# Move the high-part multiply of the Q/K split from VectorE to GpSimd in the attention phase

A Trainium2 kernel in raw Bass, reviewed for correctness before it was run.

## The reference

~~~python
import numpy as np
import jax
import jax.numpy as jnp
def _softmax(x, axis=-1):
    return jax.nn.softmax(x, axis=axis)
def _gelu(x):
    return jax.nn.gelu(x, approximate=True)
def _silu(x):
    return jax.nn.silu(x)
def _sigmoid(x):
    return jax.nn.sigmoid(x)
def _layernorm(x, axis=-1, eps=1e-05):
    m = jnp.mean(x, axis=axis, keepdims=True)
    v = jnp.var(x, axis=axis, keepdims=True)
    return (x - m) / jnp.sqrt(v + eps)
def _scatter_add(tgt, idx, src, axis=0):
    return tgt.at[idx].add(src)
def _segment_sum(src, seg, n):
    return jax.ops.segment_sum(src, seg, n)
kernel_name = 'mk_xattn_ffn_d1_seqx_r8_dfa3d9'
def setup_inputs(seed: int=0):
    np.random.seed(seed)
    _w = jnp.asarray
    def _rec_inputs():
        import jax
        import jax.numpy as jnp
        _rk = jax.random.key(seed)
        x = -0.0002928 + 1 * jax.random.normal(jax.random.fold_in(_rk, 1), (8, 256, 128), jnp.float32)
        _lenS = 256 - jax.random.randint(jax.random.fold_in(_rk, 7), (8,), 0, max(1, 256 // 4) + 1, jnp.int32)
        _lenS2 = 256 - jax.random.randint(jax.random.fold_in(_rk, 8), (8,), 0, max(1, 256 // 4) + 1, jnp.int32)
        _ctx_1024P = jax.random.normal(jax.random.fold_in(_rk, 11), (8, 16, 128), jnp.float32)
        _ctx_1024c = jax.random.dirichlet(jax.random.fold_in(_rk, 511), 0.3 * jnp.ones((16,), jnp.float32), (8, 256))
        _ctx_1024t = jnp.einsum('bsk,bkd->bsd', _ctx_1024c, _ctx_1024P)
        _ctx_1024t = _ctx_1024t * jax.lax.rsqrt(jnp.mean(jnp.square(_ctx_1024t)) + 1e-12) * 0.953939
        ctx_1024 = -1.39393e-06 + 0.999914 * (_ctx_1024t + 0.3 * jax.random.normal(jax.random.fold_in(_rk, 611), (8, 256, 128), jnp.float32))
        _validS = jnp.arange(256)[None, :] < _lenS[:, None]
        _validS2 = jnp.arange(256)[None, :] < _lenS2[:, None]
        _causal = jnp.tril(jnp.ones((256, 256), dtype=bool))
        mask_BxSxS2_ik0 = jnp.where(jnp.broadcast_to(_validS2[:, None, :], (8, 256, 256)), 0, 1).astype(jnp.int32)
        return (x, ctx_1024, mask_BxSxS2_ik0)
    x, ctx_1024, mask_BxSxS2_ik0 = _rec_inputs()
    def _L0_xattn_setup():
        import jax, jax.numpy as jnp
        import numpy as np
        B, S, D, H = (2, 256, 128, 16)
        DK = D // H
        def _proj(x, w, b):
            y = jnp.einsum('bsd,ed->bse', x, w) + b
            return y.reshape(x.shape[0], -1, H, DK).transpose(0, 2, 1, 3)
        key = jax.random.key(seed)
        ks = jax.random.split(key, 12)
        scale = 1.0 / np.sqrt(D)
        inp = {'query': jax.random.normal(ks[0], (B, S, D), dtype=jnp.float32), 'key': jax.random.normal(ks[1], (B, S, D), dtype=jnp.float32), 'value': jax.random.normal(ks[2], (B, S, D), dtype=jnp.float32), 'mask': jnp.broadcast_to(jnp.tril(jnp.ones((S, S), dtype=jnp.int32)), (B, S, S)), 'wq': jax.random.normal(ks[3], (D, D), dtype=jnp.float32) * scale, 'bq': jnp.zeros((D,), dtype=jnp.float32), 'wk': jax.random.normal(ks[4], (D, D), dtype=jnp.float32) * scale, 'bk': jnp.zeros((D,), dtype=jnp.float32), 'wv': jax.random.normal(ks[5], (D, D), dtype=jnp.float32) * scale, 'bv': jnp.zeros((D,), dtype=jnp.float32), 'wo': jax.random.normal(ks[6], (D, D), dtype=jnp.float32) * scale, 'bo': jnp.zeros((D,), dtype=jnp.float32)}
        return inp
    _L0_xattn_all = _L0_xattn_setup()
    _L0_xattn_in = {k: v for k, v in _L0_xattn_all.items() if k in ('wq', 'bq', 'wk', 'bk', 'wv', 'bv', 'wo', 'bo')}
    del _L0_xattn_all
    def _L0_ffn_setup():
        import jax, jax.numpy as jnp
        import numpy as np
        B, T, C, E, H = (2, 256, 128, 4, 2730)
        key = jax.random.key(seed)
        ks = jax.random.split(key, 5)
        s = 0.02
        return {'x': jax.random.normal(ks[0], (B, T, C), dtype=jnp.float32), 'gate_w': jax.random.normal(ks[1], (E, C, H), dtype=jnp.float32) * s, 'gate_b': jnp.zeros((E, H), dtype=jnp.float32), 'up_w': jax.random.normal(ks[2], (E, C, H), dtype=jnp.float32) * s, 'up_b': jnp.zeros((E, H), dtype=jnp.float32), 'down_w': jax.random.normal(ks[3], (E, H, C), dtype=jnp.float32) * s, 'down_b': jnp.zeros((E, C), dtype=jnp.float32), 'router_w': jax.random.normal(ks[4], (C, E), dtype=jnp.float32) * s}
    _L0_ffn_all = _L0_ffn_setup()
    _L0_ffn_in = {k: v for k, v in _L0_ffn_all.items() if k in ('gate_w', 'gate_b', 'up_w', 'up_b', 'down_w', 'down_b', 'router_w')}
    del _L0_ffn_all
    return {'x': x, 'ctx_1024': ctx_1024, 'mask_BxSxS2_ik0': mask_BxSxS2_ik0, 'L0_xattn_wq': _L0_xattn_in['wq'], 'L0_xattn_bq': _L0_xattn_in['bq'], 'L0_xattn_wk': _L0_xattn_in['wk'], 'L0_xattn_bk': _L0_xattn_in['bk'], 'L0_xattn_wv': _L0_xattn_in['wv'], 'L0_xattn_bv': _L0_xattn_in['bv'], 'L0_xattn_wo': _L0_xattn_in['wo'], 'L0_xattn_bo': _L0_xattn_in['bo'], 'L0_ffn_gate_w': _L0_ffn_in['gate_w'], 'L0_ffn_gate_b': _L0_ffn_in['gate_b'], 'L0_ffn_up_w': _L0_ffn_in['up_w'], 'L0_ffn_up_b': _L0_ffn_in['up_b'], 'L0_ffn_down_w': _L0_ffn_in['down_w'], 'L0_ffn_down_b': _L0_ffn_in['down_b'], 'L0_ffn_router_w': _L0_ffn_in['router_w']}
def reference(x, ctx_1024, mask_BxSxS2_ik0, L0_xattn_wq, L0_xattn_bq, L0_xattn_wk, L0_xattn_bk, L0_xattn_wv, L0_xattn_bv, L0_xattn_wo, L0_xattn_bo, L0_ffn_gate_w, L0_ffn_gate_b, L0_ffn_up_w, L0_ffn_up_b, L0_ffn_down_w, L0_ffn_down_b, L0_ffn_router_w):
    import jax
    import jax.numpy as jnp
    def _L0_xattn_ref(query, key, value, mask, wq, bq, wk, bk, wv, bv, wo, bo):
        import jax, jax.numpy as jnp
        import numpy as np
        B, S, D, H = (2, 256, 128, 16)
        DK = D // H
        def _proj(x, w, b):
            y = jnp.einsum('bsd,ed->bse', x, w) + b
            return y.reshape(x.shape[0], -1, H, DK).transpose(0, 2, 1, 3)
        q = _proj(query, wq, bq)
        k = _proj(key, wk, bk)
        v = _proj(value, wv, bv)
        scores = jnp.einsum('bhqd,bhkd->bhqk', q, k) / jnp.sqrt(jnp.float32(DK))
        scores = jnp.where(mask[:, None, :, :] == 0, -jnp.inf, scores)
        p_attn = jax.nn.softmax(scores, axis=-1)
        x = jnp.einsum('bhqk,bhkd->bhqd', p_attn, v)
        x = x.transpose(0, 2, 1, 3).reshape(query.shape[0], -1, H * DK)
        return jnp.einsum('bsd,ed->bse', x, wo) + bo
    def _L0_ffn_ref(x, gate_w, gate_b, up_w, up_b, down_w, down_b, router_w):
        import jax, jax.numpy as jnp
        import numpy as np
        B, T, C, E, H = (2, 256, 128, 4, 2730)
        logits = jnp.einsum('btc,ce->bte', x, router_w)
        topk_vals, topk_idx = jax.lax.top_k(logits, 2)
        topk_weights = jax.nn.softmax(topk_vals, axis=-1)
        weights = jnp.sum(jax.nn.one_hot(topk_idx, E, dtype=x.dtype) * topk_weights[..., None], axis=-2)
        gate = jax.nn.silu(jnp.einsum('btc,ech->beth', x, gate_w) + gate_b[None, :, None, :])
        up = jnp.einsum('btc,ech->beth', x, up_w) + up_b[None, :, None, :]
        hidden = gate * up
        expert_out = jnp.einsum('beth,ehc->betc', hidden, down_w) + down_b[None, :, None, :]
        mixed = jnp.einsum('betc,bte->btc', expert_out, weights)
        return mixed
    x = x + _L0_xattn_ref(_layernorm(x, axis=-1), ctx_1024, ctx_1024, mask_BxSxS2_ik0, L0_xattn_wq, L0_xattn_bq, L0_xattn_wk, L0_xattn_bk, L0_xattn_wv, L0_xattn_bv, L0_xattn_wo, L0_xattn_bo)
    x = x + _L0_ffn_ref(_layernorm(x, axis=-1), L0_ffn_gate_w, L0_ffn_gate_b, L0_ffn_up_w, L0_ffn_up_b, L0_ffn_down_w, L0_ffn_down_b, L0_ffn_router_w)
    return x
_drawn_inputs = setup_inputs
def setup_inputs(seed=0):
    import zlib
    import numpy as np
    out = dict(_drawn_inputs(seed))
    spreads = {'L0_xattn_bq': (0.0, 0.287),
     'L0_xattn_bk': (0.0, 0.8),
     'L0_xattn_bv': (0.0, 0.1),
     'L0_xattn_bo': (0.0, 0.1),
     'L0_ffn_gate_b': (0.0, 0.8),
     'L0_ffn_up_b': (0.0, 0.8),
     'L0_ffn_down_b': (0.0, 0.1)}
    factors = {'L0_ffn_gate_w': 3.101, 'L0_ffn_up_w': 3.084, 'L0_ffn_down_w': 2.833}
    for name, (base, spread) in spreads.items():
        noise = np.random.default_rng([zlib.crc32(name.encode()), seed]).standard_normal(out[name].shape)
        drawn = base * np.exp(spread * noise) if base else spread * noise
        out[name] = jnp.asarray(drawn.astype(out[name].dtype))
    for name, factor in factors.items():
        out[name] = (out[name] * factor).astype(out[name].dtype)
    return out
~~~

## The kernel before

This version passed the check below.

Parts that the change does not touch are left out, as marked.

~~~python
from contextlib import ExitStack
import concourse.bass as bass
from concourse import mybir
from concourse.alu_op_type import AluOpType as ALU
ACT = mybir.ActivationFunctionType
AX = mybir.AxisListType
F32, F32R, BF16, I32 = mybir.dt.float32, mybir.dt.float32r, mybir.dt.bfloat16, mybir.dt.int32
P = 128
B, S, D = 8, 256, 128
HEADS, DK = 16, 8
QT = S // P
G = 4
HG = HEADS // G
UNITS = QT * G
TOK = B * S
TILES = TOK // P
E, H = 4, 2730
FULL = H // P
TAIL = H - FULL * P
CH = FULL + 1
WRING = 3
TN = 512
TT = TOK // TN
STEPS = CH * TT
LAG = 2
UP0 = 64
SCALE = float(DK) ** -0.5
NEG = -3e38
LEAST = -3e38
EPS = 1e-5
C_ID, C_LOQ, C_LOK, C_HEAD, C_GE, C_GT, C_N = 0, P, P + 1, P + 2, P + 6, P + 22, P + 38
TASKS = [("TX", 1, 0), ("QK0", 2, 0), ("QK1", 3, 0), ("OVT1", 3, 1), ("QK2", 4, 0), ("OT", 4, 1),
         ("QK3", 5, 0), ("WO", 5, 1), ("V", 6, 0), ("OVT0", 7, 1)]
FRONT = ["TX", "QK0", "QK1", "QK2", "QK3", "V"]
BACK = ["OVT1", "OT", "WO"]
def tasks_of(first, last):
    return [t for t in TASKS if not (first and t[0] in BACK) and not (last and t[0] in FRONT)]
def tasks_before(b, first):
    return len(FRONT) if first else len(TASKS) * b + len(FRONT) + len(tasks_of(True, False)) - len(TASKS)
def need(engine, sem, value):
    if not isinstance(value, int) or value > 0:
        engine.wait_ge(sem, value)
def program(nc, x, ctxT, mask, wts, bqk, bv, bo, consts, wfull, wtail, dbT, router, wscratch, out):
    ctx = ExitStack()
    with ctx:
        def sb(name, shape, dt=F32):
            return ctx.enter_context(nc.sbuf_tensor(name, shape, dt))
        def sem(name):
            return ctx.enter_context(nc.semaphore(name))
        cst = sb("cst", [P, C_N])
        ident = cst[:, C_ID:C_ID + P]
        w4 = sb("w4", [P, 4, P])
        wqk = sb("wqk", [P, 2, G, 4, 32])
# ... lines 54 to 66 left out
        maskb = [sb(f"maskb{s}", [P, QT, S], BF16) for s in range(2)]
        qkf = [sb(f"qkf{r}", [P, 2, S]) for r in range(2)]
        qkhi = [sb(f"qkhi{r}", [P, 2, S], F32R) for r in range(2)]
        qkpack = [sb(f"qkpack{s}", [P, G, 2, S], F32R) for s in range(2)]
        qhead = [sb(f"qhead{s}", [P, G, HG, S], F32R) for s in range(2)]
# ... lines 72 to 115 left out
        bank = [ctx.enter_context(nc.psum_tensor(f"bank{n}", [P, TN], F32)) for n in range(8)]
# ... lines 117 to 125 left out
        s_mb = sem("maskb_made")
        s_task, s_read = sem("task_done"), sem("task_read")
        s_qkf = sem("qk_copied")
        s_qkhi, s_pack, s_qh = sem("qk_high_rows_made"), sem("qk_packed"), sem("qhead_made")
        s_sc, s_top, s_nt = sem("scores_done"), sem("top_made"), sem("negtop_made")
        s_exp, s_pt = sem("probs_made"), sem("probs_transposed")
# ... lines 132 to 147 left out
        def batches(engine, core):
            core(0, 0, 0, True, False)
            with engine.Fori(0, (B - 2) // 2) as i:
                core(2 * i + 1, 1, i, False, False)
                core(2 * i + 2, 0, i + 1, False, False)
            core(B - 1, 1, (B - 1) // 2, False, True)
        def experts(engine, expert):
            expert(0, True)
            with engine.Fori(1, E) as e:
                expert(e, False)
        def chunks(engine, e, triple):
            triple(0, True)
            with engine.Fori(1, FULL // WRING) as i:
                triple(WRING * i, False)
        @block.sync
        def _(sp):
            sp.dma_start(x1[:, :, :], x.rearrange("(t p) c -> p t c", p=P)).then_inc(s_x, 16)
            sp.dma_start(cst[:, :], consts).then_inc(s_cst, 16)
            sp.dma_start(bqk_sb[:, :, :], bqk).then_inc(s_cst, 16)
            sp.dma_start(w4[:, :, :], wts).then_inc(s_w4, 16)
            sp.dma_start(bv_sb[:, :], bv.partition_broadcast(P)).then_inc(s_w4, 16)
            sp.dma_start(bo_sb[:, :], bo.partition_broadcast(P)).then_inc(s_w4, 16)
            def load_batch(b, slot):
                if not isinstance(b, int):
                    sp.wait_ge(s_task, tasks_before(b - 1, False))
                sp.dma_start(ctx_sb[slot][:, :], ctxT[:, bass.ds(b * S, S)]).then_inc(s_ctx[slot], 16)
                need(sp, s_mb, b - 1)
                sp.dma_start(mask_sb[slot][:, :, :],
                             mask[bass.ds(b * S, S), :].rearrange("(t p) k -> p t k", p=P)).then_inc(s_mask[slot], 16)
# ... lines 177 to 180 left out
            with sp.Fori(0, (B - 2) // 2) as i:
                load_batch(2 * i + 2, 0)
                load_batch(2 * i + 3, 1)
            def load_chunk(e, c, r, before):
                need(sp, s_w, before)
                sp.dma_start(wraw[r][:, :], wfull[bass.ds((e * FULL + c) * P, P), :]).then_inc(s_raw[r], 16)
            def load_tail(e):
                need(sp, s_w, CH * e)
                sp.dma_start(wtraw[:, :], wtail[bass.ds(e * P, P), :]).then_inc(s_rawt, 16)
            def load_expert(e, first, stored):
                def triple(c, head):
                    for r in range(WRING):
                        if head:
                            load_chunk(e, c + r, r, 0 if first else CH * (e - 1) + FULL - WRING + r + 1)
                        else:
                            load_chunk(e, c + r, r, CH * e + c + r - WRING + 1)
                    if head and stored:
                        sp.wait_ge(s_wTc, 1)
                        sp.dma_start(wscratch.rearrange("(r p) -> r p", p=P), mixwT[:, :]).then_inc(s_wst, 16)
                        sp.wait_ge(s_wst, 16)
                        sp.dma_start(mixb[:, :], wscratch.partition_broadcast(P)).then_inc(s_mixb, 16)
                chunks(sp, e, triple)
                load_tail(e)
            load_expert(0, True, True)
            with sp.Fori(1, E) as e:
                load_expert(e, False, False)
            for t in range(TT):
                sp.wait_ge(s_add, TT * E + t + 1)
                sp.dma_start(out[:, t * TN:(t + 1) * TN], acc[:, t, :]).then_inc(s_out, 16)
            sp.wait_ge(s_out, 16 * TT)
        @block.gpsimd
        def _(pool):
            for s in range(2):
                pool.memset(vaug[s][:, :, :, :], 0.0).then_inc(s_psetup, 1)
            pool.wait_ge(s_psetup, 2)
            for s in range(2):
                pool.memset(vaug[s][:, :, :, DK:DK + 1], 1.0).then_inc(s_psetup, 1)
            pool.memset(expo[:, :], -0.5).then_inc(s_psetup, 1)
            pool.memset(one[:, :], 1.0).then_inc(s_psetup, 1)
            for r in range(2):
                pool.memset(htail[r][:, :].bitcast(F32), 0.0).then_inc(s_psetup, 1)
            pool.wait_ge(s_psetup, 8)
            pool.wait_ge(s_var, 1)
            pool.tensor_tensor(rstd[:, :], mv[:, :, 1], expo[:, :], ALU.pow).then_inc(s_rstd, 1)
            def qheads(b, slot):
                for g in range(G):
                    if g == 0:
                        need(pool, s_sc, UNITS * (b - 1))
                    pool.wait_ge(s_qkhi, G * b + g + 1)
                    pool.tensor_tensor(qkpack[slot][:, g, :, :], qkf[g % 2][:, :, :], qkhi[g % 2][:, :, :].bitcast(F32),
                                       ALU.subtract).then_inc(s_pack, 1)
                    pool.wait_ge(s_pack, G * b + g + 1)
                    pool.tensor_tensor(qhead[slot][:, g, :, :],
                                       qkpack[slot][:, g, 0, :].bitcast(F32).unsqueeze(1).to_broadcast([P, HG, S]),
                                       cst[:, C_HEAD:C_HEAD + HG].unsqueeze(2).to_broadcast([P, HG, S]),
                                       ALU.mult).then_inc(s_qh, 1)
                    if g == 0:
                        pool.tensor_tensor(x1[:, bass.ds(QT * b, QT), :], x1[:, bass.ds(QT * b, QT), :],
                                           bo_sb[:, :].unsqueeze(1).to_broadcast([P, QT, P]), ALU.add).then_inc(s_xb, 1)
            pool.wait_ge(s_w4, 48)
            qheads(0, 0)
            qheads(1, 1)
            with pool.Fori(0, (B - 2) // 2) as i:
                qheads(2 * i + 2, 0)
                qheads(2 * i + 3, 1)
            pool.wait_ge(s_var2, 1)
            pool.tensor_tensor(rstd[:, :], mv[:, :, 1], expo[:, :], ALU.pow).then_inc(s_rstd2, 1)
            def split(raw, hi, lo, bias, count):
                w = hi.shape[-1]
                pool.tensor_tensor(hi[:, :], raw[:, 0:w], one[:, :].to_broadcast([P, w]), ALU.mult).then_inc(s_wh, 1)
                pool.tensor_copy(bias[:, :], raw[:, w:w + 2])
                pool.wait_ge(s_wh, count)
                pool.tensor_tensor(lo[:, :], raw[:, 0:w], hi[:, :].bitcast(F32), ALU.subtract).then_inc(s_w, 1)
            def add_shares(e):
                for t in range(TT):
                    pool.wait_ge(s_mix, TT * e + t + 1)
                    pool.tensor_tensor(acc[:, t, :], acc[:, t, :], mixed[t][:, :], ALU.add).then_inc(s_add, 1)
            def expert(e, first):
                def triple(c, head):
                    for r in range(WRING):
                        pool.wait_ge(s_raw[r], 16 * (FULL // WRING * e + (0 if head else c // WRING) + 1))
                        if not head:
                            pool.wait_ge(s_down, STEPS * e + TT * (c + r - WRING) + TT)
                        elif not first:
                            pool.wait_ge(s_down, STEPS * (e - 1) + TT * (FULL - WRING + r) + TT)
                        split(wraw[r], whi[r], wlo[r], wbias[r], CH * e + c + r + 1)
                    if head and first:
                        pool.wait_ge(s_add, TT)
                    if head and not first:
                        add_shares(e - 1)
                triple(0, True)
                with pool.Fori(1, FULL // WRING) as i:
# ... lines 273 to 276 left out
                pool.wait_ge(s_rawt, 16 * (e + 1))
                need(pool, s_down, STEPS * e)
                split(wtraw, wthi, wtlo, wtbias, CH * e + CH)
            experts(pool, expert)
            add_shares(E - 1)
        @block.scalar
        def _(act):
            def read_task(name, b, first, last, count, fb, fslot, bb):
                if name == "TX":
                    act.wait_ge(s_task, count)
                    act.activation(xnT[:, :], misc[:, 0:S], ACT.Copy).then_inc(s_read, 1)
                elif name[:2] == "QK":
                    g = int(name[2])
                    act.wait_ge(s_task, count)
                    need(act, s_pack, G * fb + g - 1)
                    for n in range(2):
                        ins = act.activation(qkf[g % 2][:, n, :], misc[:, n * S:(n + 1) * S], ACT.Identity,
                                             bias=bqk_sb[:, n, g:g + 1])
                    ins.then_inc(s_read, 1)
                elif name == "OT":
                    act.wait_ge(s_task, count)
                    act.activation(oT[:, :], misc[:, 0:S], ACT.Copy).then_inc(s_read, 1)
            def half1(m, parity):
                act.wait_ge(s_pt, 2 * m + 2)
                need(act, s_pv, m - 1)
                act.activation(probT[parity][:, 2:4, :, :], ptb[1][:, :], ACT.Copy).then_inc(s_pt1, 1)
            def exponentials(m, u, half):
                if half == 0:
                    act.wait_ge(s_nt, m + 1)
                    need(act, s_pt, 2 * (m - 1))
                for j in (2 * half, 2 * half + 1):
                    ins = act.activation(prob[u % 2][:, j, :], masked[u % 2][:, j, :],
                                         ACT.Exp, bias=negtop[u % 4][:, j:j + 1], scale=SCALE)
                if half == 1:
                    ins.then_inc(s_exp, 1)
            def copy_ov(count, transposed):
                act.wait_ge(s_pv, count)
                need(act, s_task, transposed)
                act.activation(ov[:, :, :], ovb[:, :], ACT.Copy).then_inc(s_ov, 1)
            def core(b, slot, k, first, last):
                order = tasks_of(first, last)
                base = tasks_before(b, first)
                def run(u, pos):
                    for n, (name, at, where) in enumerate(order):
                        if (at, where) == (u, pos):
                            read_task(name, b, first, last, base + n + 1, b + 1, 1 - slot, b - 1)
                for u in range(UNITS):
                    n = UNITS * b + u
                    if not (first and u == 0):
                        exponentials(n - 1, (u - 1) % UNITS, 0)
                    run(u, 0)
                    if not (first and u == 0):
                        exponentials(n - 1, (u - 1) % UNITS, 1)
                    if not (first and u < 2):
                        half1(n - 2, u % 2)
                    if u == 6:
                        copy_ov(UNITS * b + G, 0 if first else base + 1 + [t[0] for t in order].index("OVT1"))
                    if u == 2 and not first:
                        copy_ov(UNITS * b, base)
                    run(u, 1)
            act.wait_ge(s_cst, 32)
            for n, name in enumerate(FRONT):
                read_task(name, 0, True, False, n + 1, 0, 0, 0)
            batches(act, core)
            exponentials(UNITS * B - 1, UNITS - 1, 0)
            exponentials(UNITS * B - 1, UNITS - 1, 1)
            half1(UNITS * B - 2, 0)
            half1(UNITS * B - 1, 1)
            base = tasks_before(B - 1, False) + len(tasks_of(False, True))
            copy_ov(UNITS * B, base)
            read_task("OT", B - 1, False, True, base + 2, 0, 0, B - 1)
            for t in range(TT):
                act.wait_ge(s_x1t, t + 1)
# ... lines 350 to 355 left out
            def high(c, t, step):
                act.wait_ge(s_h, step + 1)
                need(act, s_down, step - 1)
                if c == FULL:
                    act.activation(htail[t % 2][0:TAIL, :], hid[t % 2][0:TAIL, :], ACT.Copy).then_inc(s_hhi, 1)
                else:
                    act.activation(hhi[t % 2][:, :], hid[t % 2][:, :], ACT.Copy).then_inc(s_hhi, 1)
            def step(c, bias, t, number, first, before):
                rows = TAIL if c == FULL else P
                act.wait_ge(s_gate, number + 1)
                need(act, s_h, number - 1)
                act.activation(gact[t % 2][0:rows, :], bank[t % 2][0:rows, :], ACT.Silu,
                               bias=bias[0:rows, 0:1]).then_inc(s_silu, 1)
                if not first:
                    high(before, (t - 1) % TT, number - 1)
            def expert(e, head):
                def chunk(c, c_is, bias, first_chunk):
                    for t in range(TT):
                        step(c_is, bias, t, STEPS * e + TT * c + t, head and first_chunk and t == 0,
                             FULL if first_chunk and t == 0 else (c_is if t else 0))
                for r in range(WRING):
                    chunk(r, 0, wbias[r], r == 0)
                with act.Fori(1, FULL // WRING) as i:
                    for r in range(WRING):
                        chunk(WRING * i + r, 0, wbias[r], False)
                chunk(FULL, FULL, wtbias, False)
            experts(act, expert)
            high(FULL, TT - 1, STEPS * E - 1)
        @block.vector
        def _(dve):
            dve.wait_ge(s_cst, 32)
            dve.wait_ge(s_w4, 48)
            for n in range(2):
                dve.tensor_copy(wqk[:, n, :, :, :], w4[:, n, :].rearrange("p (g c) -> p g c", g=G).unsqueeze(2)
                                .to_broadcast([P, G, 4, 32])).then_inc(s_setup, 1)
            dve.wait_ge(s_x, 16)
            for t in range(TILES):
                ins = dve.bn_stats(stat[:, t, :], x1[:, t, :])
            ins.then_inc(s_stat, 1)
            dve.wait_ge(s_stat, 1)
            for t in range(TILES):
                ins = dve.bn_aggr(mv[:, t, :], stat[:, t, :])
            ins.then_inc(s_stat, 1)
            dve.wait_ge(s_stat, 2)
            dve.tensor_scalar(mv[:, :, 1], mv[:, :, 1], EPS, None, ALU.add).then_inc(s_var, 1)
            def prepare(b, slot, k):
                dve.wait_ge(s_rstd, 1)
                for qt in range(QT):
                    t = QT * b + qt
                    ins = dve.tensor_scalar(xn[:, qt, :], x1[:, bass.ds(t, 1), :], mv[:, bass.ds(t, 1), 0],
                                            rstd[:, bass.ds(t, 1)], ALU.subtract, ALU.mult)
                ins.then_inc(s_xn, 1)
                dve.wait_ge(s_mask[slot], 16 * (k + 1))
                need(dve, s_sc, UNITS * (b - 1))
                dve.tensor_scalar(maskb[slot][:, :, :], mask_sb[slot][:, :, :], 0.0, NEG, ALU.is_equal, ALU.mult).then_inc(s_mb, 1)
            def read_task(name, count, fb, fslot, bb):
                if name[:2] == "QK":
                    g = int(name[2])
                    dve.wait_ge(s_read, count)
                    need(dve, s_pack, G * fb + g - 1)
                    for n, col in ((0, C_LOQ), (1, C_LOK)):
                        ins = dve.tensor_scalar(qkhi[g % 2][:, n, :], qkf[g % 2][:, n, :], cst[:, col:col + 1], None, ALU.mult)
                    ins.then_inc(s_qkhi, 1)
                elif name == "V":
                    dve.wait_ge(s_task, count)
                    need(dve, s_pv, UNITS * (fb - 1))
                    dve.tensor_tensor(vaug[fslot][:, :, :, 0:DK],
                                      misc[:, 0:S].rearrange("p (t h d) -> p t h d", t=QT, d=DK),
                                      bv_sb[:, :].rearrange("p (h d) -> p h d", d=DK).unsqueeze(1).to_broadcast([P, QT, HEADS, DK]),
                                      ALU.add).then_inc(s_read, 1)
                elif name[:3] == "OVT":
                    qt = int(name[3])
                    tile = QT * (bb + 1 if qt == 0 else bb) + qt
                    dve.wait_ge(s_task, count)
                    o = misc[:, :].rearrange("p (h r) -> p h r", r=32)
                    dve.reciprocal(rden[:, :], o[:, :, DK]).then_inc(s_rden, 1)
                    dve.wait_ge(s_rden, tile + 1)
                    dve.tensor_tensor(onat[:, qt, :].rearrange("p (h d) -> p h d", d=DK), o[:, :, 0:DK],
                                      rden[:, :].unsqueeze(2).to_broadcast([P, HEADS, DK]),
                                      ALU.mult).then_inc(s_read, 1)
                elif name == "WO":
                    dve.wait_ge(s_task, count)
                    dve.wait_ge(s_xb, bb + 1)
                    tiles = bass.ds(QT * bb, QT)
                    dve.tensor_tensor(x1[:, tiles, :], misc[:, 0:S].rearrange("p (t c) -> p t c", t=QT),
                                      x1[:, tiles, :], ALU.add).then_inc(s_read, 1)
                    dve.wait_ge(s_read, count)
                    for qt in range(QT):
                        ins = dve.bn_stats(stat[:, bass.ds(QT * bb + qt, 1), :], x1[:, bass.ds(QT * bb + qt, 1), :])
                    ins.then_inc(s_stat2, 1)
            def core(b, slot, k, first, last):
                order = tasks_of(first, last)
                base = tasks_before(b, first)
                def run(u, pos):
                    for n, (name, at, where) in enumerate(order):
                        if (at, 1 if name[:2] == "QK" else where) == (u, pos):
                            read_task(name, base + n + 1, b + 1, 1 - slot, b - 1)
                for u in range(UNITS):
                    n = UNITS * b + u
                    qt = u // G
                    dve.wait_ge(s_sc, n + 1)
                    need(dve, s_exp, n - 1)
                    dve.memset(turn[:, u:u + 1], 0.0)
                    for j in range(HG):
                        ins = dve.tensor_tensor_reduce(
                            out=masked[u % 2][:, j, :], in0=scores[u % 2][j // 2][:, (j % 2) * S:(j % 2 + 1) * S],
                            in1=maskb[slot][:, qt, :], scale=1.0, scalar=LEAST, op0=ALU.add, op1=ALU.max,
                            accum_out=top[u % 4][:, j:j + 1])
                    ins.then_inc(s_top, 1)
                    run(u, 0)
                    dve.wait_ge(s_top, n + 1)
                    dve.tensor_scalar(negtop[u % 4][:, :], top[u % 4][:, :], 2.0, -SCALE / 2,
                                      ALU.mult, ALU.mult).then_inc(s_nt, 1)
                    if not (first and u < 2):
                        half0(n - 2, u % 2)
                    if u == 0 and not last:
                        prepare(b + 1, 1 - slot, k if slot == 0 else k + 1)
                    run(u, 1)
            def half0(m, parity):
                dve.wait_ge(s_pt, 2 * m + 1)
                need(dve, s_pv, m - 1)
                dve.tensor_copy(probT[parity][:, 0:2, :, :], ptb[0][:, :]).then_inc(s_pt0, 1)
            prepare(0, 0, 0)
            dve.wait_ge(s_psetup, 8)
            dve.wait_ge(s_w4, 48)
            for n, name in enumerate(FRONT):
                read_task(name, n + 1, 0, 0, 0)
            batches(dve, core)
            half0(UNITS * B - 2, 0)
            half0(UNITS * B - 1, 1)
            base = tasks_before(B - 1, False) + len(tasks_of(False, True))
            for n, name in enumerate(BACK):
                read_task(name, base + n + 1, 0, 0, B - 1)
            dve.wait_ge(s_stat2, B)
            for t in range(TILES):
                ins = dve.bn_aggr(mv[:, t, :], stat[:, t, :])
            ins.then_inc(s_stat2, 1)
            dve.wait_ge(s_stat2, B + 1)
            dve.tensor_scalar(mv[:, :, 1], mv[:, :, 1], EPS, None, ALU.add).then_inc(s_var2, 1)
            dve.wait_ge(s_rstd2, 1)
            for t in range(TILES):
                dve.tensor_scalar(xn2[:, t, :], x1[:, t, :], mv[:, t, 0:1], rstd[:, t:t + 1],
                                  ALU.subtract, ALU.mult).then_inc(s_xn2, 1)
            for t in range(TT):
                dve.wait_ge(s_xhi, t + 1)
# ... lines 501 to 504 left out
            dve.wait_ge(s_top2, 1)
            other = lg[:, :, :].unsqueeze(2).to_broadcast([P, TILES, E, E])
            own = lg[:, :, :].unsqueeze(3).to_broadcast([P, TILES, E, E])
            dve.tensor_tensor(cge[:, :, :, :], other, own, ALU.is_ge).then_inc(s_top2, 1)
            dve.tensor_tensor(cgt[:, :, :, :], other, own, ALU.is_gt).then_inc(s_top2, 1)
            dve.tensor_reduce(ltop[:, :], lg[:, :, :], AX.X, ALU.max).then_inc(s_top2, 1)
            dve.wait_ge(s_top2, 4)
            before = cst[:, C_GE:C_GE + E * E].rearrange("p (e f) -> p e f", f=E).unsqueeze(1).to_broadcast([P, TILES, E, E])
            after = cst[:, C_GT:C_GT + E * E].rearrange("p (e f) -> p e f", f=E).unsqueeze(1).to_broadcast([P, TILES, E, E])
            dve.tensor_tensor(lg[:, :, :], lg[:, :, :], ltop[:, :].unsqueeze(2).to_broadcast([P, TILES, E]),
                              ALU.subtract).then_inc(s_top2, 1)
            dve.tensor_tensor(cge[:, :, :, :], cge[:, :, :, :], before, ALU.mult).then_inc(s_top2, 1)
            dve.tensor_tensor(cgt[:, :, :, :], cgt[:, :, :, :], after, ALU.mult).then_inc(s_top2, 1)
            dve.wait_ge(s_top2, 7)
            dve.tensor_tensor(cge[:, :, :, :], cge[:, :, :, :], cgt[:, :, :, :], ALU.add).then_inc(s_top2, 1)
# ... lines 520 to 523 left out
            dve.scalar_tensor_tensor(out=rank[:, :, :], in0=rank[:, :, :], scalar=1.5, in1=wexp[:, :, :],
                                     op0=ALU.is_lt, op1=ALU.mult).then_inc(s_top2, 1)
            dve.wait_ge(s_top2, 10)
            dve.tensor_reduce(wsum[:, :], rank[:, :, :], AX.X, ALU.add).then_inc(s_top2, 1)
# ... lines 528 to 530 left out
            dve.tensor_tensor(mixw[:, :, :].rearrange("p e t -> p t e"), rank[:, :, :],
                              ltop[:, :].unsqueeze(2).to_broadcast([P, TILES, E]), ALU.mult).then_inc(s_top2, 1)
            dve.wait_ge(s_wT, 1)
            dve.tensor_copy(mixwT[:, :], bank[5][0:E * TILES, 0:P]).then_inc(s_wTc, 1)
            dve.wait_ge(s_ffnc, 32)
            def low(c, t, step):
                dve.wait_ge(s_hhi, step + 1)
                need(dve, s_down, step - 1)
                if c == FULL:
                    dve.tensor_tensor(htail[t % 2][UP0:UP0 + TAIL, :], hid[t % 2][0:TAIL, :],
                                      htail[t % 2][0:TAIL, :].bitcast(F32), ALU.subtract).then_inc(s_hlo, 1)
                else:
                    dve.tensor_tensor(hlo[t % 2][:, :], hid[t % 2][:, :], hhi[t % 2][:, :].bitcast(F32),
                                      ALU.subtract).then_inc(s_hlo, 1)
            def mix(e, t):
# ... lines 546 to 549 left out
                dve.scalar_tensor_tensor(out=mixed[t][:, :], in0=bank[4 + t][:, :], scalar=db_sb[:, bass.ds(e, 1)],
                                         in1=mixb[:, bass.ds(e * TOK + t * TN, TN)], op0=ALU.add,
                                         op1=ALU.mult).then_inc(s_mix, 1)
            def step(c_is, bias, t, number, ups, first, before):
                dve.wait_ge(s_silu, number + 1)
                need(dve, s_hlo, number - 1)
                if c_is == FULL:
                    dve.scalar_tensor_tensor(out=hid[t % 2][0:TAIL, :], in0=bank[t % 2][UP0:UP0 + TAIL, :],
                                             scalar=bias[UP0:UP0 + TAIL, 1:2],
                                             in1=gact[t % 2][0:TAIL, :], op0=ALU.add, op1=ALU.mult).then_inc(s_h, 1)
                else:
                    dve.wait_ge(s_up, ups)
                    dve.scalar_tensor_tensor(out=hid[t % 2][:, :], in0=bank[2 + t % 2][:, :],
                                             scalar=bias[:, 1:2], in1=gact[t % 2][:, :],
                                             op0=ALU.add, op1=ALU.mult).then_inc(s_h, 1)
                if not first:
                    low(before, (t - 1) % TT, number - 1)
            def expert(e, head):
                def chunk(c, c_is, bias, first_chunk):
                    for t in range(TT):
                        step(c_is, bias, t, STEPS * e + TT * c + t, (STEPS - TT) * e + TT * c + t + 1, head and first_chunk and t == 0,
                             FULL if first_chunk and t == 0 else (c_is if t else 0))
                        if first_chunk and not head:
                            mix(e - 1, t)
                for r in range(WRING):
                    chunk(r, 0, wbias[r], r == 0)
                with dve.Fori(1, FULL // WRING) as i:
                    for r in range(WRING):
                        chunk(WRING * i + r, 0, wbias[r], False)
                chunk(FULL, FULL, wtbias, False)
            experts(dve, expert)
            low(FULL, TT - 1, STEPS * E - 1)
# ... lines 582 to 584 left out
        def _(pe):
            def run_task(name, count, fb, fslot, fk, bb, bslot):
                need(pe, s_read, count - 1)
                if name == "TX":
                    pe.wait_ge(s_xn, fb + 1)
                    for qt in range(QT):
                        ins = pe.transpose(misc[:, qt * P:(qt + 1) * P], xn[:, qt, :], ident)
                    ins.then_inc(s_task, 1)
                elif name[:2] == "QK":
                    g = int(name[2])
                    pe.wait_ge(s_ctx[fslot], 16 * (fk + 1))
                    for n, moving in ((0, xnT), (1, ctx_sb[fslot])):
                        ins = pe.matmul(misc[:, n * S:(n + 1) * S], wqk[:, n, g, :, :].rearrange("p q c -> p (q c)"), moving[:, :], start=True, stop=True)
                    ins.then_inc(s_task, 1)
                elif name == "V":
                    for kt in range(QT):
                        ins = pe.matmul(misc[:, kt * P:(kt + 1) * P], ctx_sb[fslot][:, kt * P:(kt + 1) * P], w4[:, 2, :],
                                        start=True, stop=True)
                    ins.then_inc(s_task, 1)
                elif name[:3] == "OVT":
                    qt = int(name[3])
                    pe.wait_ge(s_ov, QT * (bb + 1 if qt == 0 else bb) + qt + 1)
                    for g in range(G):
                        ins = pe.transpose(misc[:, g * P:(g + 1) * P], ov[:, g, :], ident)
                    ins.then_inc(s_task, 1)
                elif name == "OT":
                    for qt in range(QT):
                        ins = pe.transpose(misc[:, qt * P:(qt + 1) * P], onat[:, qt, :], ident)
                    ins.then_inc(s_task, 1)
                elif name == "WO":
                    for qt in range(QT):
                        ins = pe.matmul(misc[:, qt * P:(qt + 1) * P], oT[:, qt * P:(qt + 1) * P], w4[:, 3, :],
                                        start=True, stop=True)
                    ins.then_inc(s_task, 1)
            def score(b, slot, u):
                n = UNITS * b + u
                qt, g = u // G, u % G
                if qt == 0:
                    pe.wait_ge(s_qh, G * b + g + 1)
                need(pe, s_top, n - 1)
                for j in range(HG):
                    ins = pe.matmul(scores[u % 2][j // 2][:, (j % 2) * S:(j % 2 + 1) * S],
# ... lines 627 to 629 left out
            def transpose_probs(m, parity):
                pe.wait_ge(s_exp, m + 1)
                for half, copied in ((0, s_pt0), (1, s_pt1)):
                    need(pe, copied, m)
                    for j in range(2):
                        for kt in range(QT):
# ... lines 636 to 638 left out
            def weigh_values(m, slot, u, tiles):
# ... lines 640 to 642 left out
                if g == 0:
                    need(pe, s_ov, tiles)
                for kt in range(QT):
                    for j in range(HG):
# ... lines 647 to 649 left out
            def core(b, slot, k, first, last):
                order = tasks_of(first, last)
                base = tasks_before(b, first)
                fk = k if slot == 0 else k + 1
                def run(u, pos):
                    for n, (name, at, where) in enumerate(order):
                        if (at, where) == (u, pos):
                            run_task(name, base + n + 1, b + 1, 1 - slot, fk, b - 1, 1 - slot)
                for u in range(UNITS):
# ... lines 659 to 663 left out
                    if u == 3:
                        pe.wait_ge(s_read, base)
                    if not (first and u < 3):
                        weigh_values(n - 3, slot if u >= 3 else 1 - slot, (u - 3) % UNITS,
# ... lines 668 to 683 left out
            for n, name in enumerate(BACK):
                run_task(name, base + n + 1, 0, 0, 0, B - 1, 1)
            pe.wait_ge(s_read, base + len(BACK))
            for t in range(TT):
                need(pe, s_add, t - 1)
# ... lines 689 to 711 left out
            def down(c_is, r, t, number, start, mixed_before):
# ... lines 713 to 716 left out
                if c_is == FULL:
                    pe.matmul(dst, wthi[:, P:2 * P], htail[t % 2][:, :], start=False, stop=False)
                    pe.matmul(dst, wtlo[:, P:2 * P], htail[t % 2][:, :], start=False, stop=True).then_inc(s_down, 1)
                else:
                    hi, lo = whi[r][:, 2 * P:3 * P], wlo[r][:, 2 * P:3 * P]
                    pe.matmul(dst, hi, hhi[t % 2][:, :], start=start, stop=False)
                    pe.matmul(dst, hi, hlo[t % 2][:, :], start=False, stop=False)
                    pe.matmul(dst, lo, hhi[t % 2][:, :], start=False, stop=False).then_inc(s_down, 1)
            def expert(e, head):
                def chunk(c, c_is, r, kind):
# ... lines 727 to 754 left out
def kernel(x, ctx_1024, mask_BxSxS2_ik0, L0_xattn_wq, L0_xattn_bq, L0_xattn_wk, L0_xattn_bk, L0_xattn_wv,
# ... lines 756 to 799 left out
    for name, v in arrays.items():
        v = np.ascontiguousarray(v)
        fed[f"in_{name}"] = v
        args.append(nc.dram_tensor(f"in_{name}", v.shape, mybir.dt.from_np(v.dtype), kind="ExternalInput").ap())
    args.append(nc.dram_tensor("mixw_scratch", (E * TOK,), F32, kind="Internal").ap())
    args.append(nc.dram_tensor("outT", (P, TOK), F32, kind="ExternalOutput").ap())
# ... lines 806 to 809 left out
~~~

## The change

The fp32 scores are built from rounded high and low rows of Q and K. The step that makes the high rows (`qkhi`) moves from two VectorE `tensor_scalar` instructions to one GpSimd `tensor_tensor` that broadcasts the adjacent columns `C_LOQ` and `C_LOK`. GpSimd already consumes `qkhi` in the next instruction, so one cross-engine hop disappears and the busy VectorE sheds eight instructions a batch. GpSimd now waits directly on `s_read` for each QK copy, with counts derived from the same task tables the other engines use.

~~~diff
--- before.py
+++ after.py
@@ -222,9 +222,14 @@
             pool.wait_ge(s_psetup, 8)
             pool.wait_ge(s_var, 1)
             pool.tensor_tensor(rstd[:, :], mv[:, :, 1], expo[:, :], ALU.pow).then_inc(s_rstd, 1)
             def qheads(b, slot):
+                names = FRONT if isinstance(b, int) and b == 0 else [t[0] for t in tasks_of(isinstance(b, int), False)]
+                base = 0 if names == FRONT else tasks_before(b - 1, isinstance(b, int))
                 for g in range(G):
+                    pool.wait_ge(s_read, base + names.index(f"QK{g}") + 1)
+                    pool.tensor_tensor(qkhi[g % 2][:, :, :], qkf[g % 2][:, :, :],
+                                       cst[:, C_LOQ:C_LOQ + 2].unsqueeze(2).to_broadcast([P, 2, S]), ALU.mult).then_inc(s_qkhi, 1)
                     if g == 0:
                         need(pool, s_sc, UNITS * (b - 1))
                     pool.wait_ge(s_qkhi, G * b + g + 1)
                     pool.tensor_tensor(qkpack[slot][:, g, :, :], qkf[g % 2][:, :, :], qkhi[g % 2][:, :, :].bitcast(F32),
@@ -408,16 +413,9 @@
                 dve.wait_ge(s_mask[slot], 16 * (k + 1))
                 need(dve, s_sc, UNITS * (b - 1))
                 dve.tensor_scalar(maskb[slot][:, :, :], mask_sb[slot][:, :, :], 0.0, NEG, ALU.is_equal, ALU.mult).then_inc(s_mb, 1)
             def read_task(name, count, fb, fslot, bb):
-                if name[:2] == "QK":
-                    g = int(name[2])
-                    dve.wait_ge(s_read, count)
-                    need(dve, s_pack, G * fb + g - 1)
-                    for n, col in ((0, C_LOQ), (1, C_LOK)):
-                        ins = dve.tensor_scalar(qkhi[g % 2][:, n, :], qkf[g % 2][:, n, :], cst[:, col:col + 1], None, ALU.mult)
-                    ins.then_inc(s_qkhi, 1)
-                elif name == "V":
+                if name == "V":
                     dve.wait_ge(s_task, count)
                     need(dve, s_pv, UNITS * (fb - 1))
                     dve.tensor_tensor(vaug[fslot][:, :, :, 0:DK],
                                       misc[:, 0:S].rearrange("p (t h d) -> p t h d", t=QT, d=DK),
@@ -447,9 +445,9 @@
                 order = tasks_of(first, last)
                 base = tasks_before(b, first)
                 def run(u, pos):
                     for n, (name, at, where) in enumerate(order):
-                        if (at, 1 if name[:2] == "QK" else where) == (u, pos):
+                        if (at, where) == (u, pos):
                             read_task(name, base + n + 1, b + 1, 1 - slot, b - 1)
                 for u in range(UNITS):
                     n = UNITS * b + u
                     qt = u // G
~~~

## The check

The check is the build for the chip, then a run in the instruction-level simulator with its race detector on. The run must end, and the outputs must be finite and agree with the reference within bounds. The ways it can end:

A. it passes
B. a data race: two accesses to the same memory (SBUF, PSUM or DRAM) that nothing orders, a PSUM bank conflict among them
C. a semaphore race: a wait that different increments can meet, or an increment or clear that is not ordered with a wait and can change what the wait sees
D. deadlock or hang: instructions wait on each other for ever, whether the build finds the cycle, the simulator stops, or the run times out
E. NaN or inf turns up in an output or on the way
F. wrong values: finite, but they differ from the reference by more than the check allows
G. a read of memory that was never written or still holds another tile's data, or an access out of bounds
H. the build refuses the kernel: no space, an operand or instruction that the hardware rules do not allow, or a check of the builder such as low-precision accumulation
I. the chip stops the program with an error

## The review, before the run

**Counts of `s_read` on GpSimd.**
- Batch 0 uses `FRONT` with base 0, so QK0..QK3 wait for 2, 3, 4, 5.
- Batch 1 uses `tasks_of(True, False)`, seven names, with base `tasks_before(0, True)` = 6. The waits are 8, 9, 10, 11.
- Batches 2..7 use all ten tasks with base 10(b-1)+3. For b=2 the base is 13 = 6+7, and the waits are 15, 16, 18, 20.
- These equal the counts ACT uses in the matching `core`. Every `s_read` increment is serialised by `need(pe, s_read, count - 1)`, so no wait can be met by a different increment.

**`qkf` and `qkhi`.** ACT rewrites `qkf[g % 2]` only after `need(act, s_pack, G * fb + g - 1)`. That pack follows the new multiply and its `s_qkhi` wait. `qkhi[g % 2]` is rewritten after GpSimd itself waited on `s_pack` for g-2. `s_qkhi` still rises once per group. Safe.

**`x1` plus `bo`.** GpSimd adds in place after VectorE's `prepare(b)` has read the tile. VectorE no longer signals GpSimd directly. The order survives through `s_xn`, the PE's TX, ACT, QK0 and `s_read`. Safe.

**`cst`.** GpSimd never waits on `s_cst`, but ACT does before its first `s_read` increment. Safe.

**Deadlock.** GpSimd waits for the same task reads VectorE waited for. ACT's QK2 needs pack 0, which of that batch's QK copies needs only QK0. No cycle.

**Operands and numerics.** `cst[:, C_LOQ:C_LOQ + 2].unsqueeze(2)` gives LOQ to n=0 and LOK to n=1. GpSimd already writes F32R by multiply in `split`, with the same style of broadcast in `qhead`. The VectorE schedule change to `(at, where)` leaves V, OVT and WO where they were.

**What VectorE lost: the least trusted place.** The removed branch also contained `dve.wait_ge(s_read, count)` and `need(dve, s_pack, G * fb + g - 1)`. At QK2 of batch 0 the latter waited for pack 0. That pack followed VectorE's own `s_qkhi` increment, which came after `prepare(0, 0, 0)` in program order. So VectorE had a semaphore proof that its write of `maskb[0]` was complete.

Now trace VectorE from `prepare(0, 0, 0)`:
1. It writes `xn` (increments `s_xn`), then `maskb[0]` (increments `s_mb`).
2. It waits `s_psetup` 8 and `s_w4` 48. Neither comes from VectorE.
3. For V it waits `s_task` 6. That chain goes back through PE, ACT and GpSimd to `s_xn`, which was incremented before the mask write.
4. In core 0, u=0, it waits `s_sc` 1, which comes from `s_qh` 1, GpSimd and `s_read` 2. It again reaches only `s_xn`.
5. `tensor_tensor_reduce` reads `in1=maskb[slot][:, qt, :]`.

Only SP waits on `s_mb`, for the mask slot. The PE's visible waits on `s_read` at 6 are the TX task at u=1 and `pe.wait_ge(s_read, base)` at u=3, both placed after unit 0's score. So no semaphore orders the `maskb[0]` write with its first reads.

Later batches are covered: `prepare(b + 1)` runs at u=0, and `dve.wait_ge(s_top, n + 1)` at u=1 proves it complete before the next core.

The Trainium skill's "VectorE: DVE Perf Modes" says the pipeline drain is no visibility fence for a same-engine read-after-write, though it found one intervening instruction enough on silicon. Here V's add and the `turn` memset intervene, so silicon and the values are probably fine. The kernel, however, guards other same-engine dependencies on VectorE and GpSimd: `dve.wait_ge(s_rden, tile + 1)`, `pool.wait_ge(s_psetup, 2)`, and even the write-after-read `need(dve, s_hlo, number - 1)`. That suggests the race detector demands a semaphore. If it accepts VectorE program order, the version passes.

**Chances.** A 0.34, B 0.58, C 0.02, D 0.02, E 0.005, F 0.015, G 0.005, H 0.01, I 0.005.

Forecast: B

## The result

The version failed with a data race.

~~~text
RaceCondition: Single-core race (core 0)
READ(maskb0) without proper synchronization with prior op WRITE(maskb0) which is DVE instruction #38, but this READ is only synchronized with DVE instructions through #37.
Prior Instruction I-1829 : DVE TensorScalarPtr wait:S[mask_loaded0]>=16 out=[dt.bfloat16@maskb0_set:[[512, 128], [1, 512]]] in=[dt.int32@mask0_set:[[512, 128], [1, 512]], 0, -300000000000000000000000000000000000000] op0=AluOpType.is_equal reverse0=False op1=AluOpType.mult reverse1=False apply_transpose=False is_tensor_scalar_addr=False is_scalar_tensor_tensor=False is_tensor_tensor_scan=False negate_second_output=False  update:S[maskb_made]++1
Current Instruction I-1836 : DVE TENSOR_TENSOR_REDUCE_ADD_MAX out=[dt.float32@masked0_set:[[1024, 128], [1, 256]], dt.float32@top0_set:[[4, 128], [1, 1]]] in=[dt.float32@bank0_set:[[512, 128], [1, 256]], dt.bfloat16@maskb0_set:[[512, 128], [1, 256]], -300000000000000000000000000000000000000, 1] isa_opcode=174 verify=True op_name=TENSOR_TENSOR_REDUCE_ADD_MAX rd1_en=True subdim=0 shape=CustomDveShape.TTSS imm2=0.0 row=1 perf_max=0 stateful=False 
~~~

## The repair

A later version passed the same check. Against the failing version:

~~~diff
--- before.py
+++ after.py
@@ -447,18 +447,20 @@
                 def run(u, pos):
                     for n, (name, at, where) in enumerate(order):
                         if (at, where) == (u, pos):
                             read_task(name, base + n + 1, b + 1, 1 - slot, b - 1)
                 for u in range(UNITS):
                     n = UNITS * b + u
                     qt = u // G
                     dve.wait_ge(s_sc, n + 1)
                     need(dve, s_exp, n - 1)
+                    if u == 0:
+                        dve.wait_ge(s_mb, b + 1)
                     dve.memset(turn[:, u:u + 1], 0.0)
                     for j in range(HG):
                         ins = dve.tensor_tensor_reduce(
                             out=masked[u % 2][:, j, :], in0=scores[u % 2][j // 2][:, (j % 2) * S:(j % 2 + 1) * S],
                             in1=maskb[slot][:, qt, :], scale=1.0, scalar=LEAST, op0=ALU.add, op1=ALU.max,
                             accum_out=top[u % 4][:, j:j + 1])
                     ins.then_inc(s_top, 1)
                     run(u, 0)
                     dve.wait_ge(s_top, n + 1)
~~~

## Why

**The fault.** The change takes the QK branch out of VectorE's `read_task`, and with it the only proof VectorE had that its first mask was written. The write in question is in `prepare(0, 0, 0)`:

`dve.tensor_scalar(maskb[slot][:, :, :], mask_sb[slot][:, :, :], 0.0, NEG, ALU.is_equal, ALU.mult).then_inc(s_mb, 1)`

The first read is `in1=maskb[slot][:, qt, :]` in unit 0 of `core(0, 0, 0, True, False)`. Both are on VectorE, but the race detector does not accept program order alone as proof that the write has finished.

**Before the change.** VectorE produced `qkhi` after `prepare(0, 0, 0)` and incremented `s_qkhi` there. GpSimd's pack 0 waited for that, `s_qh` followed, the PE's first score waited on `s_qh`, and VectorE waited on `s_sc`. So `dve.wait_ge(s_sc, n + 1)` led back to a VectorE instruction later than the mask write. The wait on `s_pack` at QK2 led back to the same place.

**After the change.** GpSimd increments `s_qkhi` itself. The chain behind `s_sc` ≥ 1 is now:
- `s_qh` 1 and `s_pack` 1, by GpSimd;
- `s_read` 2, by ACT for QK0;
- `s_task` 2, by the PE;
- `s_read` 1 and `s_task` 1, for TX;
- `s_xn` 1, by VectorE.

VectorE's wait on `s_task` ≥ 6 for V, also on the way, ends at the same `s_xn`; those on `s_psetup` and `s_w4` lead back to no VectorE instruction. That increment sits on the instruction just before the mask write.

**The numbers in the message.** VectorE's data instructions in program order are 2 copies into `wqk`, 16 `bn_stats`, 16 `bn_aggr` and 1 add of `EPS`, which makes 35. The two `xn` instructions are #36 and #37, and #37 carries `then_inc(s_xn, 1)`. The mask write is #38. This matches "DVE instruction #38" and "only synchronized with DVE instructions through #37". The reader's operands, `masked0`, `top0` and 256 columns of `bank0`, fit unit 0, j = 0. The prior instruction updates `maskb_made`, on which only SP waits in the printed code.

**Later batches.** `prepare(b + 1)` runs at u = 0 of batch b. At u = 1 VectorE waits `dve.wait_ge(s_top, n + 1)`, met by its own later instruction, so the next mask is proven written before its core starts.

**The repair.** The two added lines are the whole diff: `if u == 0:` and `dve.wait_ge(s_mb, b + 1)`. `s_mb` rises once per `prepare`, so the value b + 1 is reached only when the mask of batch b has been written. The increment lies earlier in VectorE's own program, so the wait cannot deadlock. This is a true completion wait on the write itself. It cures the missing order and does not merely hide it from the checker. For batches 1 to 7 it adds no order that was missing.

The GpSimd multiply, its `s_read` counts and the new `(at, where)` test all stay in the repaired version, which passed. They are not faults in themselves; only the lost order was.

**Not settled.** No run shows stale mask data. The failing run stopped at the detector, so whether the values would have come out right is not shown.

## On a chip

Harm on a chip looks unlikely but no run shows it: the Trainium skill's "VectorE: DVE Perf Modes" reports stale same-engine reads without a semaphore, and that one intervening VectorE instruction removed them in the cases measured there. Here the V add, with its wait on another engine, and the `turn` memset stand between the write and the read, so on that page's evidence the checker objects to a missing guarantee more than to a likely wrong value.

## The review in hindsight

The forecast of B was right, and the buffer, the writer and the reader were all named. The deciding step was to ask what the deleted branch had ordered besides `qkhi`: "VectorE had a semaphore proof that its write of `maskb[0]` was complete." It then followed the remaining VectorE waits back to their sources and found that the one on `s_sc`, like the one on `s_task`, "again reaches only `s_xn`", incremented one instruction before the mask write. That is the gap between #37 and #38 in the tool's message.

It also cleared the later batches correctly by the `s_top` wait at u = 1.

One point was incomplete. It credited the old proof to the `s_pack` wait at QK2 alone. The old `s_sc` wait carried the same proof through `s_qh`, `s_pack` and VectorE's `s_qkhi`, as the printed waits show.

## What to carry to other kernels

When work moves from one engine to another, list every wait and increment that leaves with it, and ask which unrelated writes those had been proving complete. For a read after write between compute instructions of one engine, check for an explicit drain between them, or for a wait that leads back to the completion of the write itself or, as the race detector accepted here on VectorE, of a later compute instruction of that engine (a drain serves too, but not another sequencer-only instruction or a DMA it issues); with no drain between, a chain that ends one instruction earlier does not count for the race detector, even with other instructions in between. Check the prologue separately, since the steady loop may be covered by waits that the first trip has not yet reached. The direct cure is to wait on the semaphore that the write itself increments, at a count that cannot be reached before that write completes.
